# A change to a kernel

A Trainium2 kernel in raw Bass. Each change is traced through the code before it is run; then its result is given, and at the end why.

## The reference

~~~python
import numpy as np
import jax
import jax.numpy as jnp
def _softmax(x, axis=-1):
    return jax.nn.softmax(x, axis=axis)
def _gelu(x):
    return jax.nn.gelu(x, approximate=True)
def _silu(x):
    return jax.nn.silu(x)
def _sigmoid(x):
    return jax.nn.sigmoid(x)
def _layernorm(x, axis=-1, eps=1e-05):
    m = jnp.mean(x, axis=axis, keepdims=True)
    v = jnp.var(x, axis=axis, keepdims=True)
    return (x - m) / jnp.sqrt(v + eps)
def _scatter_add(tgt, idx, src, axis=0):
    return tgt.at[idx].add(src)
def _segment_sum(src, seg, n):
    return jax.ops.segment_sum(src, seg, n)
kernel_name = 'mk_seq_postln_d1_jaxref_r4_94fb8f'
def setup_inputs(seed: int=0):
    np.random.seed(seed)
    _w = jnp.asarray
    def _L0_attn_setup():
        import math
        import jax, jax.numpy as jnp
        import numpy as np
        N_EMBD = 256
        N_HEAD = 16
        NUM_BUCKETS = 32
        MAX_DISTANCE = 128
        def _relative_position_bucket(relative_position, num_buckets=NUM_BUCKETS, max_distance=MAX_DISTANCE):
            rp = -jnp.minimum(relative_position, 0)
            max_exact = num_buckets // 2
            is_small = rp < max_exact
            rp_large = max_exact + (jnp.log(rp.astype(jnp.float32) / max_exact + 1e-10) / math.log(max_distance / max_exact) * (num_buckets - max_exact)).astype(jnp.int32)
            rp_large = jnp.minimum(rp_large, num_buckets - 1)
            return jnp.where(is_small, rp, rp_large)
        key = jax.random.key(seed)
        ks = jax.random.split(key, 6)
        B, T, C = (4, 512, N_EMBD)
        s_in = 1.0 / math.sqrt(C)
        x = jax.random.normal(ks[0], (B, T, C), dtype=jnp.float32)
        W_attn = jax.random.normal(ks[1], (3 * C, C), dtype=jnp.float32) * s_in
        b_attn = jnp.zeros((3 * C,), dtype=jnp.float32)
        W_proj = jax.random.normal(ks[2], (C, C), dtype=jnp.float32) * s_in
        b_proj = jnp.zeros((C,), dtype=jnp.float32)
        rel_emb = jax.random.normal(ks[3], (NUM_BUCKETS, N_HEAD), dtype=jnp.float32) * 0.02
        return {'x': x, 'W_attn': W_attn, 'b_attn': b_attn, 'W_proj': W_proj, 'b_proj': b_proj, 'rel_emb': rel_emb}
    _L0_attn_in = _L0_attn_setup()
    def _L0_ffn_setup():
        import jax, jax.numpy as jnp
        import numpy as np
        D_MODEL = 256
        HIDDEN = 1024
        N_ROUTING = 2
        key = jax.random.key(seed)
        ks = jax.random.split(key, 10)
        s = 0.02
        x = jax.random.normal(ks[0], (4, 1024, D_MODEL), dtype=jnp.float32)
        gate_w = jax.random.normal(ks[1], (N_ROUTING, D_MODEL), dtype=jnp.float32) * s
        w1 = jax.random.normal(ks[2], (N_ROUTING, D_MODEL, HIDDEN), dtype=jnp.float32) * s
        b1 = jax.random.normal(ks[3], (N_ROUTING, HIDDEN), dtype=jnp.float32) * s
        w2 = jax.random.normal(ks[4], (N_ROUTING, HIDDEN, D_MODEL), dtype=jnp.float32) * s
        b2 = jax.random.normal(ks[5], (N_ROUTING, D_MODEL), dtype=jnp.float32) * s
        sw1 = jax.random.normal(ks[6], (D_MODEL, HIDDEN), dtype=jnp.float32) * s
        sb1 = jax.random.normal(ks[7], (HIDDEN,), dtype=jnp.float32) * s
        sw2 = jax.random.normal(ks[8], (HIDDEN, D_MODEL), dtype=jnp.float32) * s
        sb2 = jax.random.normal(ks[9], (D_MODEL,), dtype=jnp.float32) * s
        return {'x': x, 'gate_w': gate_w, 'w1': w1, 'b1': b1, 'w2': w2, 'b2': b2, 'sw1': sw1, 'sb1': sb1, 'sw2': sw2, 'sb2': sb2}
    _L0_ffn_in = _L0_ffn_setup()
    _d = {'L0_attn_x': _L0_attn_in['x'], 'L0_attn_W_attn': _L0_attn_in['W_attn'], 'L0_attn_b_attn': _L0_attn_in['b_attn'], 'L0_attn_W_proj': _L0_attn_in['W_proj'], 'L0_attn_b_proj': _L0_attn_in['b_proj'], 'L0_attn_rel_emb': _L0_attn_in['rel_emb'], 'L0_ffn_gate_w': _L0_ffn_in['gate_w'], 'L0_ffn_w1': _L0_ffn_in['w1'], 'L0_ffn_b1': _L0_ffn_in['b1'], 'L0_ffn_w2': _L0_ffn_in['w2'], 'L0_ffn_b2': _L0_ffn_in['b2'], 'L0_ffn_sw1': _L0_ffn_in['sw1'], 'L0_ffn_sb1': _L0_ffn_in['sb1'], 'L0_ffn_sw2': _L0_ffn_in['sw2'], 'L0_ffn_sb2': _L0_ffn_in['sb2']}
    _x0 = _d['L0_attn_x']
    _d['L0_attn_x'] = jax.random.normal(jax.random.fold_in(jax.random.key(seed), 1), (4, 1024, 256), dtype=_x0.dtype)
    del _x0
    return _d
def reference(L0_attn_x, L0_attn_W_attn, L0_attn_b_attn, L0_attn_W_proj, L0_attn_b_proj, L0_attn_rel_emb, L0_ffn_gate_w, L0_ffn_w1, L0_ffn_b1, L0_ffn_w2, L0_ffn_b2, L0_ffn_sw1, L0_ffn_sb1, L0_ffn_sw2, L0_ffn_sb2):
    def _L0_attn_ref(x, W_attn, b_attn, W_proj, b_proj, rel_emb):
        import math
        import jax, jax.numpy as jnp
        import numpy as np
        N_EMBD = 256
        N_HEAD = 16
        NUM_BUCKETS = 32
        MAX_DISTANCE = 128
        def _relative_position_bucket(relative_position, num_buckets=NUM_BUCKETS, max_distance=MAX_DISTANCE):
            rp = -jnp.minimum(relative_position, 0)
            max_exact = num_buckets // 2
            is_small = rp < max_exact
            rp_large = max_exact + (jnp.log(rp.astype(jnp.float32) / max_exact + 1e-10) / math.log(max_distance / max_exact) * (num_buckets - max_exact)).astype(jnp.int32)
            rp_large = jnp.minimum(rp_large, num_buckets - 1)
            return jnp.where(is_small, rp, rp_large)
        B, T, C = x.shape
        H = N_HEAD
        D = C // H
        qkv = x @ W_attn.T + b_attn
        q, k, v = jnp.split(qkv, 3, axis=-1)
        q = q.reshape(B, T, H, D).transpose(0, 2, 1, 3)
        k = k.reshape(B, T, H, D).transpose(0, 2, 1, 3)
        v = v.reshape(B, T, H, D).transpose(0, 2, 1, 3)
        pos = jnp.arange(T)
        rel_pos = pos[None, :] - pos[:, None]
        buckets = _relative_position_bucket(rel_pos)
        rel_bias = rel_emb[buckets]
        rel_bias = rel_bias.transpose(2, 0, 1)[None]
        att = jnp.einsum('bhqd,bhkd->bhqk', q, k) * (1.0 / math.sqrt(D))
        att = att + rel_bias
        causal = jnp.tril(jnp.ones((T, T), dtype=bool))
        att = jnp.where(causal[None, None], att, -jnp.inf)
        att = jax.nn.softmax(att, axis=-1)
        y = jnp.einsum('bhqk,bhkd->bhqd', att, v)
        y = y.transpose(0, 2, 1, 3).reshape(B, T, C)
        y = y @ W_proj.T + b_proj
        return y
    def _L0_ffn_ref(x, gate_w, w1, b1, w2, b2, sw1, sb1, sw2, sb2):
        import jax, jax.numpy as jnp
        import numpy as np
        D_MODEL = 256
        HIDDEN = 1024
        N_ROUTING = 2
        B, S, D = x.shape
        xf = x.reshape(-1, D)
        gate_scores = xf @ gate_w.T
        gate_probs = jax.nn.softmax(gate_scores, axis=-1)
        top1 = jnp.argmax(gate_probs, axis=-1)
        one_hot = jax.nn.one_hot(top1, N_ROUTING, dtype=xf.dtype)
        masked = xf[None, :, :] * one_hot.T[:, :, None]
        h = jax.nn.relu(jnp.einsum('end,edh->enh', masked, w1) + b1[:, None, :])
        expert_out = jnp.einsum('enh,ehd->end', h, w2) + b2[:, None, :]
        routing_output = expert_out.sum(axis=0)
        shared = jax.nn.relu(xf @ sw1 + sb1) @ sw2 + sb2
        return (routing_output + shared).reshape(B, S, D)
    x = L0_attn_x
    x = _layernorm(x + _L0_attn_ref(x, L0_attn_W_attn, L0_attn_b_attn, L0_attn_W_proj, L0_attn_b_proj, L0_attn_rel_emb), axis=-1)
    x = _layernorm(x + _L0_ffn_ref(x, L0_ffn_gate_w, L0_ffn_w1, L0_ffn_b1, L0_ffn_w2, L0_ffn_b2, L0_ffn_sw1, L0_ffn_sb1, L0_ffn_sw2, L0_ffn_sb2), axis=-1)
    return x
_drawn_inputs = setup_inputs
def setup_inputs(seed=0):
    import zlib
    import numpy as np
    out = dict(_drawn_inputs(seed))
    spreads = {'L0_attn_b_attn': (0.0, 0.1), 'L0_attn_b_proj': (0.0, 0.1)}
    factors = {'L0_attn_rel_emb': 25.859, 'L0_ffn_b1': 5.17, 'L0_ffn_sb1': 6.774, 'L0_ffn_sb2': 2.81}
    for name, (base, spread) in spreads.items():
        noise = np.random.default_rng([zlib.crc32(name.encode()), seed]).standard_normal(out[name].shape)
        drawn = base * np.exp(spread * noise) if base else spread * noise
        out[name] = jnp.asarray(drawn.astype(out[name].dtype))
    for name, factor in factors.items():
        out[name] = (out[name] * factor).astype(out[name].dtype)
    return out
~~~

## The kernel

This version passes the check below. Parts that the changes do not touch are left out, as marked.

~~~python
from contextlib import ExitStack
import numpy as np
import concourse.bass as bass
from concourse import mybir
F32 = mybir.dt.float32
F32R = mybir.dt.float32r
I32 = mybir.dt.int32
BF16 = mybir.dt.bfloat16
ALU = mybir.AluOpType
ACT = mybir.ActivationFunctionType
AX = mybir.AxisListType
P = 128
B, T, C = 4, 1024, 256
H, D = 16, 16
HID = 1024
E = 2
KC = C // P
TT = 512
NB = TT // P
TILES = B * T // TT
TPB = T // TT
HC = HID // P
UH = 4
UNITS = H // UH
KB = T // P
BUCKETS = 32
WIN = 2 * P
NPART = 2
STACK = 3 * D
GUARD = 2
KROWS = STACK + GUARD
ROWS_H = 64
EPS = 1e-5
ROW = C + 8
SLOTS_D = B * T + TT
EXP_TILES = TILES + 1
MASKED = -1.0e30
EXP_TOP = 72.0
EXP_BOTTOM = 65.0
NORM_SLACK = 1.015
SELF_SLACK = 0.01
# ... lines 42 to 50 stand in the diff
def output_pieces():
    summed, out = set(), []
    for s, blocks in enumerate(STEPS):
        pieces = []
        for half, j, q, w, col in blocks:
            at = q
            while at < q + w:
                end = at + P
                while end < q + w and ((half, end) in summed) == ((half, at) in summed):
                    end += P
                last = s + 1 == HALF_END[half] and (half, j) == [x[:2] for x in blocks if x[0] == half][-1] and end == q + w
                fresh = at == q and not any(x[0] == half for x in summed)
                pieces.append((half, j, at, end - at, col + at - q, fresh, last))
                at = end
            summed |= {(half, x) for x in range(q, q + w, P)}
        out.append(pieces)
    return out
PIECES = output_pieces()
PAIRS = UH // 2
SLOTS = 3
PBUFS = 6
ST_DMAS = 10
SKEW = 16
AP_UNITS = 2
def near(step):
    out = []
    for half, j, q, w, col in step:
        first = TT * half + q - P * j
        if first < WIN:
            out.append((col, min(w, WIN - first), first))
    return out
NEAR_STEPS = [s for s in range(NSTEP) if near(STEPS[s])]
def bucket_rows():
# ... lines 84 to 89 left out
    rows = np.zeros((BUCKETS, 3 * P), np.float32)
    rows[bucket, np.arange(3 * P)] += 1
    rows[BUCKETS - 1] -= 1
    return rows
def build(nc, x, w_attn, b_attn, w_proj, b_proj, rel_emb, gate_w, w1, b1, w2, b2, sw1, sb1, sw2, sb2,
          buckets, out):
    with ExitStack() as ctx:
# ... lines 97 to 110 left out
        slots = ctx.enter_context(nc.psum_tensor("slots", [P, SLOTS, 2, TT], F32))
        o_ps = ctx.enter_context(nc.psum_tensor("o_ps", [P, 2, TT], F32))
        xs_d = dram("xs_d", [SLOTS_D, ROW], F32)
        base_d = dram("base_d", [SLOTS_D, C], F32)
        pad_row = sb("pad_row", [P, ROW])
        TILE_BYTES = NB * ROW * 4
# ... lines 117 to 127 left out
        with ExitStack() as held:
# ... lines 129 to 138 left out
            first = project_in(nc, ctx, ready, slots, o_ps, ident, wp_hi, wp_lo, bp_row, v_all, shared_at, y_at, bias_t, wide, neg_guard, guard_fill, qk_d, guard_d, pad_row, rs_at,
                               k_st, v_st, q_first, st_ld, x_tiles, w_attn, b_attn, w_proj, b_proj, rel_emb, buckets)
            exact = exact_maxima(nc, ctx, ready, slots, o_ps, ident, bias_t, wide, qk_d, guard_d, q_first, st_ld, shared_at)
            heads = attend(nc, ctx, ready, slots, o_ps, v_all, bias_t, neg_guard, y_t, qk_d, guard_d, k_st, v_st,
                           [q_first, q_second], st_ld, shared_at, shared_w, shared_raw, sw1, sw2, tile, divide, rs_row,
                           xs_d, base_d, pad_row)
        ffn = feed_forward(nc, ctx, ready, slots, o_ps, ident, shared_w, shared_raw, shared_at, y_at, xs_d, base_d, pad_row,
# ... lines 146 to 177 left out
class Ready:
    def __init__(self, nc, keep):
# ... lines 180 to 188 left out
        self.pads = sem("pads_ready")
# ... lines 190 to 193 left out
def load_parts(sp, q_rows, k_rows, first, k_st, q_st, loaded):
    for side in range(2):
        at = ROWS_H * side
        heads = slice(first + side, first + side + UH - 1, 2)
# ... lines 198 to 201 left out
def unit_rows(qk_d, b, g):
    rows = qk_d.rearrange("b c n (d h) t -> b c (n d) h t", d=D)
    q_rows = rows[bass.ds(b, 1), g // 2].rearrange("o r h t -> (o r) h t")
    k_rows = rows[bass.ds(b, 1), KC + g // 2].rearrange("o r h t -> (o r) h t")
    return q_rows, k_rows, UH * (g % 2)
def load_guard(sp, guard_d, b, g, q_st, loaded):
    rows = guard_d[bass.ds(b, 1)].rearrange("o g h t -> (o g) h t")
    for side in range(2):
        at = ROWS_H * side + STACK
        heads = slice(UH * g + side, UH * g + side + UH - 1, 2)
        sp.dma_start(q_st[at:at + GUARD].bitcast(F32), rows[:, heads]).then_inc(loaded, 16)
# ... lines 213 to 228 left out
def project_in(nc, keep, ready, slots, o_ps, ident, wp_hi, wp_lo, bp_row, v_all, shared_at, y_at, bias_t, wide, neg_guard, guard_fill, qk_d, guard_d, pad_row, rs_at,
               k_st, v_st, q_first, st_ld, x_tiles, w_attn, b_attn, w_proj, b_proj, rel_emb, buckets):
    HG = H // KC
    with ExitStack() as ctx:
# ... lines 233 to 245 left out
        xt = [sb("xt_hi", [P, TPB, KC, TT], F32R), overlay(nc, "xt_lo", [P, TPB, KC, TT], F32R, rs_at)]
        NC = 2 * KC
        parts = overlay(nc, "parts", [P, 2, NC, NPART, TT], F32R, y_at)
        member = sb("member", [P, 32], BF16)
        squares = overlay(nc, "squares", [P, NC, TT], BF16, shared_at + 3 * quarter)
        selfs = overlay(nc, "selfs", [P, KC, TT], BF16, shared_at + 3 * quarter + NC * TT * 2)
# ... lines 252 to 254 left out
        tops = sb("tops", [1, 16])
# ... lines 256 to 284 left out
        def sync(sp):
# ... lines 286 to 299 left out
            def spread_bias():
                sp.wait_ge(dist_sb, 1)
                sp.dma_start(bias_rows.rearrange("p h x -> h p x"),
                             by_dist[:, :].unsqueeze(1).to_broadcast([H, SKEW, 3 * P])).then_inc(dist_out, 16)
# ... lines 304 to 308 left out
            def body(b, before, after):
                for t in range(TPB):
                    n = TPB * b + t
                    if after:
# ... lines 313 to 315 left out
                    if not before and t == 0:
                        spread_bias()
                    for c in range(NC):
                        dst = qk_d[bass.ds(b, 1), c, :, :, TT * t:TT * t + TT].rearrange("o n p t -> p (o n) t")
                        sp.wait_ge(low_ok, NC * n + c + 1)
                        sp.dma_start(dst, parts[:, t, c].bitcast(F32)).then_inc(stored[t], 16)
# ... lines 322 to 333 left out
            for part in range(GUARD):
# ... lines 335 to 337 left out
                sp.dma_start(guard_d[1:B, part].rearrange("b h t -> b (h t)").rearrange("b (p n) -> p b n", p=P),
                             src.unsqueeze(1).to_broadcast([P, B - 1, P])).then_inc(ready.guard_rows, 16)
        def gpsimd(pool):
# ... lines 341 to 350 left out
            pool.memset(pad_row[:, 0:C], 0.0).then_inc(ready.ones, 1)
            pool.memset(pad_row[:, C:ROW], float(B * T)).then_inc(ready.ones, 1)
            def body(b, before, after):
# ... lines 354 to 363 left out
            pool.wait_ge(bias_in, 16 * P // SKEW)
            pool.affine_select(out=bias_t[:, :, :], in_=bias_t[:, :, :], compare_op=ALU.is_ge, fill=MASKED,
                               base=0, pattern=[[0, H], [1, WIN]], channel_multiplier=-1).then_inc(bias_ok, 1)
            body(B - 1, True, False)
        def scalar(act):
            def high_x(n, t, waits):
                act.wait_ge(xt_ps, n + 1)
                if waits:
                    act.wait_ge(v_ps, n - 1)
                nc.scalar.activation(xt[0][:, t], slots[:, 0], ACT.Copy).then_inc(xt_h, 1)
            high_x(0, 0, False)
            for n in range(8):
                act.wait_ge(wt_ps, n + 1)
                nc.scalar.activation(order(high_of(n), n), as_kept(n), ACT.Copy, scale=scale_of(n)).then_inc(wt_hi, 1)
            act.wait_ge(qkb_ok, 2)
            def body(b, before, after):
                for t in range(TPB):
                    n = TPB * b + t
                    for c in range(NC):
                        if c == NC - 1 and (t + 1 < TPB or after):
                            high_x(n + 1, (t + 1) % TPB, t or before)
                        m = NC * n + c
                        act.wait_ge(qk_ps, m + 1)
                        if c == 0 and before:
                            act.wait_ge(stored[t], 16 * NC * b)
                            act.wait_ge(self_ok, KC * (n - 1))
                        nc.scalar.activation(parts[:, t, c, 0], slots[:, 1 + c // 2, c % 2], ACT.Identity,
                                             bias=qk_bias[:, c:c + 1]).then_inc(high_ok, 1)
                        if c == 0 and n:
                            act.wait_ge(norm_ps, n)
                        act.wait_ge(high_ok, m + 1)
                        nc.scalar.activation(squares[:, c], parts[:, t, c, 0].bitcast(F32), ACT.Square).then_inc(sq_ok, 1)
# ... lines 396 to 401 stand in the diff
            dve.wait_ge(member_ok, 1)
            dve.tensor_reduce(member[:, 0:HG], ident[:, :].rearrange("p (d h) -> p h d", h=HG), AX.X, ALU.max
                              ).then_inc(member_ok, 1)
            def take_norms(n):
                dve.wait_ge(norm_ps, n + 1)
                dve.tensor_reduce(top_norm[:, bass.ds(n, 1)], norm_bank, AX.X, ALU.max).then_inc(normed, 1)
                dve.tensor_reduce(low_self[:, bass.ds(n, 1)], self_bank, AX.X, ALU.min).then_inc(normed, 1)
            def low_x(n, t):
                dve.wait_ge(xt_h, n + 1)
                dve.tensor_tensor(xt[1][:, t], slots[:, 0], xt[0][:, t].bitcast(F32), ALU.subtract).then_inc(xt_l, 1)
            def low_w(n):
                dve.wait_ge(wt_hi, n + 1)
                if n >= KC:
                    dve.tensor_tensor(order(low_of(n), n), as_kept(n), order(high_of(n), n).bitcast(F32), ALU.subtract
                                      ).then_inc(wt_lo, 1)
                    return
                for k in range(KC):
                    ins = dve.scalar_tensor_tensor(order(low_of(n), n)[:, k], as_kept(n)[:, k], scale_of(n),
                                                   order(high_of(n), n)[:, k].bitcast(F32), ALU.mult, ALU.subtract)
                ins.then_inc(wt_lo, 1)
            low_x(0, 0)
            for n in range(6):
                low_w(n)
            dve.wait_ge(ld_small, 16 * 5)
            dve.tensor_copy(qkb_perm[:, :].rearrange("n (d h) -> n d h", h=HG),
                            qkb_row[:, :].rearrange("n (h d) -> n d h", h=HG)).then_inc(perm_ok, 1)
            low_w(6)
            low_w(7)
            dve.wait_ge(qkb_ps, 1)
            dve.tensor_copy(qk_bias[:, :], o_ps[:, 1, 0:2 * KC]).then_inc(qkb_ok, 1)
            dve.wait_ge(qkb_ok, 1)
            dve.tensor_scalar(qk_bias[:, 0:KC], qk_bias[:, 0:KC], float(D) ** -0.5, None, ALU.mult).then_inc(qkb_ok, 1)
# ... lines 434 to 439 left out
            def keep_v(n, bank):
                dve.wait_ge(v_ps, n + 1)
                dve.tensor_tensor(v_all[:, bass.ds(NB * n, NB), :], bank.rearrange("p a (k c) -> p (a k) c", c=C),
                                  bv_row[:, :].unsqueeze(1).to_broadcast([P, NB, C]), ALU.add).then_inc(v_ev, 1)
            def body(b, before, after):
                for t in range(TPB):
                    n = TPB * b + t
                    for c in range(NC):
                        if c == 0 and n:
                            take_norms(n - 1)
                        if c == NC - 2 and (t + 1 < TPB or after):
# ... lines 451 to 454 left out
                    if after:
# ... lines 456 to 462 left out
            def value(i):
                return tops[:, i:i + 1]
# ... lines 465 to 489 left out
            everywhere = neg_guard[:, 0:1].to_broadcast([P, P])
# ... lines 491 to 495 left out
        def tensor(pe):
# ... lines 497 to 541 left out
            def body(b, before, after):
                for t in range(TPB):
                    n = TPB * b + t
                    pe.wait_ge(xt_l, n + 1)
                    for c in range(NC):
                        if c == 1 and (t or before):
                            norms(n - 1)
                        if t or before:
# ... lines 550 to 559 left out
                    elif after:
                        turn.b = b + 1
                        turn(n + 1, 0)
                    if not after:
# ... lines 564 to 579 left out
            pe.matmul(slots[:, 0, 0, 0:1], one_row[:, :], tops[:, 12:13], start=True, stop=True).then_inc(guard_ps, 1)
        return Stage(sync, gpsimd, scalar, vector, tensor)
def exact_maxima(nc, keep, ready, slots, o_ps, ident, bias_t, wide, qk_d, guard_d, q_first, st_ld, shared_at):
    HG = H // KC
    STEPS_C = HG * KB
    PARTS_DMAS = 8
    with ExitStack() as ctx:
# ... lines 587 to 599 left out
        def sync(sp):
            rows = qk_d.rearrange("b c n (d h) t -> b c (n d) h t", h=HG)
            sp.wait_ge(ready.wide, 1)
            with sp.If(sp.value_load(wide[:, :], min_val=0, max_val=1) != 0):
# ... lines 604 to 606 left out
                with sp.Fori(0, B) as b:
                    with sp.Fori(0, KC) as c:
                        q_rows = rows[bass.ds(b, 1), bass.ds(c, 1)].rearrange("o e r h t -> (o e r) h t")
                        k_rows = rows[bass.ds(b, 1), bass.ds(KC + c, 1)].rearrange("o e r h t -> (o e r) h t")
# ... lines 611 to 620 left out
        def vector(dve):
            dve.wait_ge(ready.wide, 1)
            with dve.If(dve.value_load(wide[:, :], min_val=0, max_val=1) != 0):
# ... lines 624 to 630 left out
                with dve.Fori(0, B) as b:
                    with dve.Fori(0, KC) as c:
                        for h in range(HG):
                            for qb in range(KB):
# ... lines 635 to 638 left out
                                width = P * (qb + 1) - first
# ... lines 640 to 642 left out
                                dve.tensor_tensor(row[:, first:first + width], row[:, first:first + width],
                                                  bias_q[:, bass.ds(c * HG + h, 1), WIN - width:WIN].rearrange("p o x -> p (o x)"),
# ... lines 645 to 656 left out
        def tensor(pe):
            pe.wait_ge(ready.wide, 1)
            with pe.If(pe.value_load(wide[:, :], min_val=0, max_val=1) != 0):
# ... lines 660 to 673 left out
                with pe.Fori(0, B) as b:
                    with pe.Fori(0, KC) as c:
                        for h in range(HG):
                            if h % UH == 0:
                                pe.wait_ge(all_ld, 16 * PARTS_DMAS * (2 * (KC * b + c) + h // UH + 1))
                            for qb in range(KB):
                                k = KB * h + qb
                                pe.wait_ge(maxed, STEPS_C * (KC * b + c) + k + 1)
                                for a in range(qb // NB + 1):
                                    w = min(P * (qb + 1) - TT * a, TT)
                                    at = ROWS_H * (h % 2)
                                    ins = pe.matmul(slots[:, k % 2, a, 0:w],
                                                    q_all[at:at + STACK, h % UH // 2, P * qb:P * qb + P],
                                                    k_all[at:at + STACK, h % UH // 2, TT * a:TT * a + w],
                                                    start=True, stop=True)
                                ins.then_inc(scored, 1)
                    pe.wait_ge(maxed, KC * STEPS_C * (b + 1) + 2)
                    pe.wait_ge(neg_ok, b + 1)
                    pe.transpose(o_ps[:, 0, 0:P], most[:, :], ident[:, :]).then_inc(most_ps, 1)
                pe.wait_ge(neg_ok, B + 1)
                pe.wait_ge(neg_out, 16 * GUARD * (B + 1) + 32)
        return Stage(sync, idle, idle, vector, tensor)
def attend(nc, keep, ready, slots, o_ps, v_all, bias_t, neg_guard, y_t, qk_d, guard_d, k_st, v_st, q_st, st_ld, shared_at,
           shared_w, shared_raw, sw1, sw2, tile, divide, rs_row, xs_d, base_d, pad_row):
    with ExitStack() as ctx:
        def sb(name, shape, dt=F32):
            return ctx.enter_context(nc.sbuf_tensor(name, shape, dt))
        def sem(name):
            return keep.enter_context(nc.semaphore(name))
        probs = sb("probs", [P, PBUFS, 2, TT])
        o_sb = overlay(nc, "o_sb", [P, UNITS, T], F32, shared_at)
        sums, rsums = divide.sums, divide.rsums
        rsum_d = nc.dram_tensor("rsum_d", [UH, UNITS, T], F32, kind="Internal").ap()
        ones_ok = ready.ones; v_in = sem("v_in")
        s_ps = sem("s_ps"); biased = sem("biased"); exped = sem("exped"); pv_read = ready.outputs; o_ev = sem("o_ev")
        sum_in = sem("sum_in")
        rsum_ok = sem("rsum_ok"); rs_out = sem("rs_out")
        sw_ld = sem("sw_ld"); sw_high = sem("sw_high"); sw_low = ready.shared_low
        SU = NSTEP * PAIRS
# ... lines 713 to 719 stand in the diff
            sp.dma_start(rsum_d.rearrange("j g (k q) -> (j g k) q", q=P), rsums[:, :]).then_inc(rs_out, 16)
            sp.wait_ge(rs_out, 16 * (b + 1))
            sp.wait_ge(y_norm, b + 1)
            for j in range(UH):
                for g2 in range(2):
                    base = D * (UH * g2 + j)
                    sp.dma_start(rs_row[base:base + D], rsum_d[j, g2::2, :].partition_broadcast(D)
                                 ).then_inc(rs_in, 16)
        def sync(sp):
            def load_stacks(b, g):
                buf = g % 2
                if g >= 2:
                    sp.wait_ge(s_ps, SB * b + SU * (g - 1))
                elif not (isinstance(b, int) and b == 0):
                    sp.wait_ge(s_ps, SB * b - SU * (1 - g))
                if g == AP_UNITS and b == 0:
                    sp.wait_ge(ready.guard_rows, 32 * GUARD)
                load_parts(sp, *unit_rows(qk_d, b, g), k_st[:, buf], q_st[buf], st_ld[buf])
                load_guard(sp, guard_d, b, g, q_st[buf], st_ld[buf])
            def move_unit(b, g):
                dst = sp.snap(b * T) if not isinstance(b, int) else b * T
                sp.wait_ge(o_ev, 2 * (UNITS * b + g + 1))
                for j in range(UH):
                    base = D * (UH * (g % 2) + j)
                    sp.dma_start(y_t[base:base + D, g // 2, bass.ds(dst, T)], o_sb[32 * j:32 * j + D, g, :]
                                 ).then_inc(y_out[g], 16)
            def move_sums(b):
                sp.wait_ge(o_ev, 2 * UNITS * (b + 1))
                for j in range(UH):
                    sp.dma_start(sums[UNITS * KB * j:UNITS * KB * (j + 1), :],
                                 o_sb[32 * j + D:32 * j + D + 1].rearrange("o g (k q) -> o (g k) q", q=P)
                                 ).then_inc(sum_in, 16)
            for t in range(TPB):
                sp.wait_ge(ready.stored[t], 16 * 2 * KC * B)
            load_stacks(0, 1)
            sp.wait_ge(ready.norms, TILES)
            for i, src in enumerate((sw1, sw2)):
# ... lines 757 to 782 stand in the diff
                else:
                    sp.wait_ge(v_in, UNITS * B)
                    tile.load_x(sp, 0)
                    tile.load_x(sp, 1)
            batches(sp, B - 1, body)
            move_sums(B - 1)
            move_unit(B - 1, UNITS - 1)
        def sync_end(sp):
            spread_sums(sp, B - 1)
        def gpsimd(pool):
            pool.sem_inc(y_norm, 1)
            tile.load_b1(pool)
            def body(b, before, after):
                if before:
                    divide.batch(pool, b - 1)
            batches(pool, B - 1, body)
            pool.wait_ge(v_in, UNITS * B)
            pool.wait_ge(y_norm, 2)
            tile.first_high_y(pool)
            tile.residual(pool, 0)
            tile.low_y(pool, 0)
            tile.residual(pool, 1)
        def scalar(act):
            act.wait_ge(ready.guard, 1)
            def body(b, before, after):
                for g in range(UNITS):
                    for s in range(NSTEP):
                        w = sum(x_[3] for x_ in STEPS[s])
                        for pair in range(PAIRS):
                            k = SU * g + PAIRS * s + pair
                            if s in NEAR_STEPS:
                                act.wait_ge(biased, NEAR_U * (UNITS * b + g) + PAIRS * NEAR_STEPS.index(s) + pair + 1)
                            else:
                                act.wait_ge(s_ps, SB * b + k + 1)
                            if k >= PBUFS or before:
                                act.wait_ge(pv_read, SB * b + k - PBUFS + 1)
                            dst, src = probs[:, k % PBUFS, :, 0:w], slots[:, k % SLOTS, :, 0:w]
                            if before or g >= AP_UNITS:
                                nc.scalar.activation(dst, src, ACT.Exp).then_inc(exped, 1)
                            else:
                                nc.scalar.activation(dst, src, ACT.Exp, bias=neg_guard[:, 0:1]).then_inc(exped, 1)
# ... lines 824 to 827 left out
                act.wait_ge(y_out[g], 16 * UH * B)
            act.wait_ge(sum_in, 16 * UH * B)
            nc.scalar.activation(shared_w[0][:, 0], shared_raw[:, 0], ACT.Copy).then_inc(sw_high, 1)
            tile.high_x1(act, 0, NB)
            nc.scalar.activation(shared_w[0][:, 1], shared_raw[:, 1], ACT.Copy).then_inc(sw_high, 1)
        def vector(dve):
            def load_v(b, g):
                src = v_all[:, bass.ds(KB * b, KB), UH * D * g:UH * D * (g + 1)]
                dve.tensor_copy(v_st[:, g, :, :, 0:D], src.rearrange("p k (h d) -> p k h d", d=D)).then_inc(v_in, 1)
            def evacuate(b, g, half):
                dve.wait_ge(pv_read, SB * b + SU * g + PAIRS * HALF_END[half])
                if half == 0 and not (isinstance(b, int) and b == 0):
                    dve.wait_ge(y_out[g], 16 * UH * b)
                    dve.wait_ge(sum_in, 16 * UH * b)
                dve.tensor_copy(o_sb[:, g, TT * half:TT * half + TT], o_ps[:, half]).then_inc(o_ev, 1)
            def invert(b):
                dve.wait_ge(sum_in, 16 * UH * (b + 1))
                dve.wait_ge(y_norm, b + 1)
                dve.reciprocal(rsums[:, :], sums[:, :]).then_inc(rsum_ok, 1)
            def shared_low(i):
                dve.wait_ge(sw_high, i + 1)
                dve.tensor_tensor(shared_w[1][:, i], shared_raw[:, i], shared_w[0][:, i].bitcast(F32), ALU.subtract
                                  ).then_inc(sw_low, 1)
            dve.wait_ge(ready.bias, 1)
            def between(b, g, s, pair, before, after):
                if (s, pair) == (0, 1) and not before and g == 0:
                    dve.wait_ge(ready.v, TPB)
                    load_v(0, 0)
                if (s, pair) == EVAC1:
                    if g >= 1:
                        evacuate(b, g - 1, 1)
                    elif before:
                        evacuate(b - 1, UNITS - 1, 1)
# ... lines 861 to 874 stand in the diff
                    for s in range(NSTEP):
                        if s in NEAR_STEPS:
                            for pair in range(PAIRS):
                                k = SU * g + PAIRS * s + pair
                                dve.wait_ge(s_ps, SB * b + k + 1)
                                h0 = UH * g + 2 * pair
                                for col, w, first in near(STEPS[s]):
                                    tile = slots[:, k % SLOTS, :, col:col + w]
                                    ins = dve.tensor_tensor(tile, tile, bias_t[:, h0:h0 + 2, first:first + w], ALU.add)
                                ins.then_inc(biased, 1)
                                between(b, g, s, pair, before, after)
                        else:
                            for pair in range(PAIRS):
                                between(b, g, s, pair, before, after)
            batches(dve, B - 1, body)
            evacuate(B - 1, UNITS - 1, 1)
            tile.norm1(dve, 0)
            invert(B - 1)
            tile.norm1_end(dve, 0)
            shared_low(0)
            tile.low_x1(dve, 0, NB)
            shared_low(1)
        def tensor(pe):
            def scores(b, i, pair, first):
                g, s = i // NSTEP, i % NSTEP
                buf = g % 2
                k = PAIRS * i + pair
                if s == 0 and pair == 0:
                    pe.wait_ge(st_ld[buf], 16 * ST_DMAS * (2 * b + g // 2 + 1))
                if k >= SLOTS:
                    pe.wait_ge(exped, SB * b + k - SLOTS + 1)
                elif not first:
                    last = max(x_ for x_ in range(SB) if x_ % SLOTS == k)
                    pe.wait_ge(exped, SB * b - SB + last + 1)
                for half, j, q, w, col in STEPS[s]:
                    q0 = TT * half + q
                    for h in range(2):
                        at = ROWS_H * h
                        ins = pe.matmul(slots[:, k % SLOTS, h, col:col + w],
                                        k_st[at:at + KROWS, buf, pair, P * j:P * j + P],
                                        q_st[buf][at:at + KROWS, pair, q0:q0 + w], start=True, stop=True)
                ins.then_inc(s_ps, 1)
            def outputs(b, i, before):
                g, s = i // NSTEP, i % NSTEP
                k = PAIRS * i
                pieces = PIECES[s]
                if s == 0:
                    if i == 0 and not before:
# ... lines 923 to 925 left out
                for i2, (half, j, q, w, col, first, last) in enumerate(pieces):
                    if first and (before or g):
# ... lines 928 to 939 left out
            def ahead(b, i, pair, before, after):
                n = UNITS * NSTEP
                if i < n:
                    scores(b, i, pair, not before)
                elif after:
                    scores(b + 1, i - n, pair, False)
            def body(b, before, after):
                for i in range(UNITS * NSTEP):
                    for pair in range(PAIRS):
                        ahead(b, i + 2, pair, before, after)
                    outputs(b, i, before)
# ... lines 951 to 979 left out
def tile_steps(nc, ctx, slots, ident, y_t, wp_hi, wp_lo, bp_row, work_at, TILE_BYTES, x_tiles, b1_d, divide):
# ... lines 981 to 987 left out
    x1 = [place(f"x1_{i}", 1 + i, [P, NB, ROW], F32) for i in range(2)]
    base = place("base", 3, [P, NB, C], F32)[:, :, :]
    yh, yl, xt_hi, xt_lo = (place(name, 4 + i, [P, KC, TT], F32R)[:, :, :]
                            for i, name in enumerate(("yh", "yl", "x1t_hi", "x1t_lo")))
    xs_sb = [place(f"xs_sb{i}", 4 + i, [P, NB, ROW], F32) for i in range(2)]
# ... lines 993 to 1014 left out
    def residual(pool, t):
        pool.wait_ge(x_ld2[t % 2], 16 * (t // 2 + 1))
        pool.tensor_tensor(x_sb[t % 2], x_sb[t % 2], bp_row[:, :].unsqueeze(1).to_broadcast([P, NB, C]), ALU.add).then_inc(xb_ok, 1)
    def first_high_y(pool):
        pool.tensor_copy(yh, y_t[:, :, 0:TT]).then_inc(yh_ok, 1)
# ... lines 1020 to 1022 left out
    def high_y(act, t):
        act.wait_ge(proj_ps, t)
        if t * TT == (B - 1) * T:
# ... lines 1026 to 1118 left out
def feed_forward(nc, ctx, ready, slots, o_ps, ident, shared_w, shared_raw, shared_at, y_at, xs_d, base_d, pad_row, out_rows, gate_w,
# ... lines 1120 to 1145 left out
    h_f = sb("h_f", [P, 2, TT]); h_hi = sb("h_hi", [P, 3, TT], F32R); h_lo = sb("h_lo", [P, 3, TT], F32R)
# ... lines 1147 to 1154 left out
    second = sb("second", [1, EXP_TILES]); row_f = sb("row_f", [1, EXP_TILES]); full = sb("full", [1, 2])
    expert_i = sb("expert_i", [1, EXP_TILES], I32)
    row_i = sb("row_i", [1, EXP_TILES], I32)
# ... lines 1158 to 1179 left out
    LAST_U = TILES + EXP_TILES - 1
# ... lines 1181 to 1202 left out
    def cols(t):
        return slice(NB * t, NB * t + NB)
    def sync_start(sp):
        sp.wait_ge(ready.outputs, NSTEP * PAIRS * UNITS * B)
# ... lines 1207 to 1211 left out
    def sync(sp):
        for n in range(E * 4):
# ... lines 1214 to 1217 left out
            else:
                src = w2[e][TT * (k - 2):TT * (k - 2) + TT, :].rearrange("(k p) c -> p k c", p=P)
# ... lines 1220 to 1230 left out
        def load_rows(j):
            nk = blocks(FIRST + j)
            src = xs_d[bass.ds(rows_of(j), P * nk)].rearrange("(k p) c -> p k c", p=P)
            sp.dma_start(xs_sb[j % 2][:, 0:nk, :], src).then_inc(xs_ld[j % 2], 16)
        def load_base(j):
            nk = blocks(FIRST + j)
            src = base_d[bass.ds(rows_of(j), P * nk)].rearrange("(k p) c -> p k c", p=P)
# ... lines 1238 to 1250 left out
        load_base(0)
        load_base(1)
        for j in range(EXP_TILES - 2):
            sp.wait_ge(xt_ps2, FIRST + j + 1)
            sp.wait_ge(id_ok, j + 1)
            load_rows(j + 2)
            sp.wait_ge(l1_ps, HC * (FIRST + j + 1))
            load_weights(j + 2)
            sp.wait_ge(acc_ok, NB * (FIRST + j + 1))
            load_base(j + 2)
        sp.wait_ge(out_done, 16 * (NB * TILES + blocks(LAST_U)))
    def gpsimd(pool):
        tile.low_y(pool, 1)
        pool.wait_ge(ready.outputs, NSTEP * PAIRS * UNITS * B)
        pool.memset(every_m[:, :], 1.0).then_inc(made, 1)
        pool.wait_ge(made, 1)
        pool.affine_select(out=before_m[:, :], in_=every_m[:, :], compare_op=ALU.is_gt, fill=0.0, base=0,
                           pattern=[[1, P]], channel_multiplier=-1).then_inc(made, 1)
        pool.iota(token_id[:, :], pattern=[[P, TILES * NB]], base=0, channel_multiplier=1,
                  allow_small_or_imprecise_dtypes=True).then_inc(made, 1)
        pool.iota(tile_start[:, :], pattern=[[TT, TILES]], base=TT // 2, channel_multiplier=0,
                  allow_small_or_imprecise_dtypes=True).then_inc(made, 1)
        for i in range(2):
            pool.memset(x1[i][:, :, C + 1:ROW], 0.0).then_inc(made, 1)
        def scatter(rows, src, t, done):
            for k in range(NB):
                pool.indirect_dma_start(rows[:, :], bass.IndirectOffsetOnAxis(slot_i[:, t % 2, k:k + 1], 0),
                                        src[:, k, :], None).then_inc(done, 16)
        def put_base(t):
            pool.wait_ge(acc_ok, NB * (t + 1))
            scatter(base_d, base, t, bs_done)
        def put_rows(t):
            pool.wait_ge(slot_ok, t + 1)
            pool.wait_ge(id_col, t + 1)
            if t == 0:
                pool.wait_ge(made, 6)
                pool.wait_ge(ready.pads, 32 * EXP_TILES)
            scatter(xs_d, x1[t % 2], t, xs_done[t % 2])
        def own_b1(j, e):
            pool.tensor_copy(b1_cur[:, j % 2, :], b1_c[:, bass.ds(1 + e, 1), :].rearrange("p o k -> p (o k)")
                             ).then_inc(b1_ok, 1)
        divide.batch(pool, B - 1)
        for t in range(LAST_T):
            if t:
                put_base(t - 1)
            if t + 2 < TILES:
                tile.residual(pool, t + 2)
            put_rows(t)
        put_rows(LAST_T)
        put_base(LAST_T - 1)
        pool.wait_ge(route_ok, 2)
        pool.wait_ge(tile.ld_b1, 16 * M)
        expert = [pool.value_load(expert_i[0:1, j:j + 1], min_val=0, max_val=1) for j in range(2)]
        for j in range(2):
            own_b1(j, expert[j])
        put_base(LAST_T)
        def put_out(j):
            for k in range(blocks(FIRST + j)):
                if j == EXP_TILES - 1 or k == 0:
                    pool.wait_ge(o_ok, NB * j + (k + 1 if j == EXP_TILES - 1 else NB))
                pool.indirect_dma_start(out_rows[:, :], bass.IndirectOffsetOnAxis(id_i[:, j % 2, k:k + 1], 0),
                                        o_out[:, k, :], None, bounds_check=B * T - 1, oob_is_err=False
                                        ).then_inc(out_done, 16)
        pool.wait_ge(const_ok, 1)
        for j in range(EXP_TILES):
            if j < 2:
                e = expert[j]
            else:
                e = pool.value_load(expert_i[0:1, j:j + 1], min_val=0, max_val=1)
                pool.wait_ge(hf_ok, HC * (FIRST + j - 1))
                own_b1(j, e)
            pool.wait_ge(xs_ld[j % 2], 16 * (j // 2 + 1))
            if j >= 2:
# ... lines 1324 to 1327 left out
            pool.tensor_tensor(bs_sb[j % 2][:, 0:nk, :], bs_sb[j % 2][:, 0:nk, :],
                               other_row[:, bass.ds(e, 1), :].to_broadcast([P, nk, C]), ALU.add).then_inc(bs_ok, 1)
            if j:
                put_out(j - 1)
        put_out(EXP_TILES - 1)
    def scalar(act):
# ... lines 1334 to 1337 left out
        def root2_last(k):
            act.wait_ge(mv2_ok, NB * (EXP_TILES - 1) + k + 1)
# ... lines 1340 to 1373 left out
    def vector(dve):
# ... lines 1375 to 1404 left out
        def place(t):
# ... lines 1406 to 1410 left out
            if t == LAST_T:
# ... lines 1412 to 1414 left out
                halved = second[:, TILES:EXP_TILES]
# ... lines 1416 to 1419 left out
                dve.tensor_scalar(full[:, 1:2], full[:, 0:1], -float(TT), float(TT * TILES), ALU.mult, ALU.add
# ... lines 1421 to 1423 left out
                dve.scalar_tensor_tensor(row_f[:, 0:TILES], second[:, 0:TILES], float(TT), tile_start[:, :], ALU.mult, ALU.add
                                         ).then_inc(first_ok, 1)
                dve.wait_ge(first_ok, 7)
                dve.tensor_scalar(row_f[:, 0:TILES], row_f[:, 0:TILES], -float(TT // 2), None, ALU.add).then_inc(first_ok, 1)
                dve.scalar_tensor_tensor(row_f[:, TILES:EXP_TILES], halved, float(TT // 2), full[:, 1:2], ALU.mult, ALU.add
# ... lines 1429 to 1473 left out
        def finish():
            j = EXP_TILES - 1
# ... lines 1476 to 1539 left out
    def tensor(pe):
        def constants():
# ... lines 1542 to 1544 left out
            for e in range(E):
                for k in range(HC):
                    for i, (a, w) in enumerate(PRODUCTS):
                        ins = pe.matmul(slots[:, 1, e, 0:C],
                                        (rb_hi, rb_lo)[a][:, e, k:k + 1].to_broadcast([P, P]),
# ... lines 1550 to 1638 left out
def token(t):
    return bass.ds(t * TT, TT)
# ... lines 1641 to 1658 left out
~~~

## The check

Each version is built for the chip and then run in the instruction-level simulator with its race detector on. The run must end, and the outputs must be finite and agree with the reference within bounds. A version can fail by a data race, a semaphore race, a deadlock, NaN or inf, wrong values, a read of memory that it has not written, or a refusal by the build. The simulator fills memory that was never written with NaN and refuses most reads of bytes that still belong to an earlier tile.

## Change 1, to the kernel above

~~~diff
--- before.py
+++ after.py
@@ -42,9 +42,10 @@
 WHOLE = [[(half, j, 0, TT, 0) for j in range(KB) if P * j <= TT * half] for half in range(TPB)]
 WIDE, MIDDLE, NARROW = ([(half, NB * half + i, P * i, TT - P * i, col) for half in range(TPB)]
                         for i, col in ((1, 0), (2, 0), (3, TT - P)))
-STEPS = [[x] for x in WHOLE[0]] + [[WIDE[0], NARROW[0]]]
-STEPS += [[MIDDLE[0], MIDDLE[1][:4] + (TT // 2,)]]
-STEPS += [[x] for x in WHOLE[1]] + [[WIDE[1], NARROW[1]]]
+FAR_LEFT, FAR_RIGHT = ((1, 0, q, TT // 2, TT // 2) for q in (0, TT // 2))
+STEPS = [[WHOLE[1][1]], [WHOLE[1][3]], [WHOLE[1][2]]] + [[x] for x in WHOLE[0]]
+STEPS += [[WIDE[0], NARROW[0]], [WIDE[1], NARROW[1]]]
+STEPS += [[MIDDLE[0], FAR_LEFT], [WHOLE[1][4]], [MIDDLE[1], FAR_RIGHT]]
 NSTEP = len(STEPS)
 HALF_END = [max(s for s in range(NSTEP) if any(x[0] == half for x in STEPS[s])) + 1 for half in range(TPB)]
 HALF_START = [min(s for s in range(NSTEP) if any(x[0] == half for x in STEPS[s])) for half in range(TPB)]
@@ -396,6 +397,7 @@
             batches(act, B - 1, body)
             act.wait_ge(wide_ok, 5)
             nc.scalar.activation(tops[:, 5:6], tops[:, 4:5], ACT.Sqrt).then_inc(root_ok, 1)
+            nc.scalar.activation(tops[:, 14:15], tops[:, 4:5], ACT.Exp, scale=-1.0)
         def vector(dve):
             dve.memset(member[:, :], 0.0).then_inc(member_ok, 1)
             dve.wait_ge(ident_ok, 1)
@@ -713,7 +715,7 @@
         SB = SU * UNITS
         NEAR_U = len(NEAR_STEPS) * PAIRS
         HG = H // KC
-        EVAC1, EVAC0, EVAC0_FIRST, REST, INVERT = (1, 1), (4, 0), (5, 1), (3, 1), (5, 0)
+        EVAC1, EVAC0, REST, INVERT = (1, 1), (NSTEP - 1, 1), (3, 1), (0, 1)
         y_out, rs_in, y_norm = divide.y_out, divide.rs_in, divide.y_norm
         def spread_sums(sp, b):
             sp.wait_ge(rsum_ok, b + 1)
@@ -757,26 +759,34 @@
                 sp.dma_start(shared_raw[:, i].rearrange("p (k c) -> p k c", c=src.shape[1]),
                              src.rearrange("(k p) c -> p k c", p=P)).then_inc(sw_ld, 16)
             def put_pads(n):
-                rows = slice(TT * n, TT * n + TT)
-                sp.dma_start(xs_d[rows].rearrange("(k p) c -> p k c", p=P),
-                             pad_row[:, :].unsqueeze(1).to_broadcast([P, NB, ROW])).then_inc(ready.pads, 16)
-                sp.dma_start(base_d[rows].rearrange("(k p) c -> p k c", p=P),
-                             pad_row[:, 0:C].unsqueeze(1).to_broadcast([P, NB, C])).then_inc(ready.pads, 16)
+                for dst, width in ((xs_d, ROW), (base_d, C)):
+                    if n:
+                        sp.wait_ge(ready.pads, 32)
+                        lines = dst.rearrange("(n a r) c -> n a (r c)", n=EXP_TILES, a=16)
+                        sp.dma_start(lines[n], lines[0]).then_inc(ready.pads, 16)
+                    else:
+                        sp.dma_start(dst[0:TT].rearrange("(k p) c -> p k c", p=P),
+                                     pad_row[:, 0:width].unsqueeze(1).to_broadcast([P, NB, width])).then_inc(ready.pads, 16)
             sp.wait_ge(ones_ok, 3)
             def body(b, before, after):
                 if before:
                     move_sums(b - 1)
                     move_unit(b - 1, UNITS - 1)
+                load_stacks(b, 2)
+                if before:
                     spread_sums(sp, b - 1)
-                load_stacks(b, 2)
-                if after:
-                    for n in range(EXP_TILES * b // (B - 1), EXP_TILES * (b + 1) // (B - 1)):
-                        put_pads(n)
+                pads = range(EXP_TILES * b // (B - 1), EXP_TILES * (b + 1) // (B - 1)) if after else ()
+                for n in pads[0:1]:
+                    put_pads(n)
                 move_unit(b, 0)
                 load_stacks(b, 3)
+                for n in pads[1:2]:
+                    put_pads(n)
                 move_unit(b, 1)
                 if after:
                     load_stacks(b + 1, 0)
+                for n in pads[2:]:
+                    put_pads(n)
                 move_unit(b, 2)
                 if after:
                     load_stacks(b + 1, 1)
@@ -861,14 +871,14 @@
                     else:
                         for g_ in range(1, UNITS):
                             load_v(0, g_)
-                if (s, pair) == (EVAC0 if g else EVAC0_FIRST):
+                if (s, pair) == EVAC0:
                     evacuate(b, g, 0)
                 if (s, pair) == REST:
                     if g >= 1 and after:
                         load_v(b + 1, g - 1)
                     if g == 0 and before:
                         load_v(b, UNITS - 1)
-                if (s, pair) == INVERT and g == 0 and before:
+                if (s, pair) == INVERT and g == 1 and before:
                     invert(b - 1)
             def body(b, before, after):
                 for g in range(UNITS):
~~~

### Trace

1. Hunks in order.
 - `STEPS`: reordered, and the block (1,0) is cut into `FAR_LEFT` and `FAR_RIGHT`. This changes `HALF_END`, `HALF_START`, `PIECES`, `NEAR_STEPS`, the use of `slots`/`o_ps`, and the counts on `biased`.
 - Scalar: an added Exp from `tops[:, 4:5]` to `tops[:, 14:15]`, with no increment.
 - Constants: `EVAC0` moves to (8,1) for all units, `INVERT` to (0,1), and `EVAC0_FIRST` goes.
 - Sync: `put_pads` copies DRAM to DRAM for n>0, the pads are spread out, and `spread_sums` comes after `load_stacks(b, 2)`.
 - Vector: `EVAC0` for every g, and `invert` at g==1.

2. Coverage of the new steps, with TT=512 and P=128:
 - s0 (1,1), s1 (1,3), s2 (1,2), s3 (0,0), all 512 wide.
 - s4 (0,1,128,384) + (0,3,384,128).
 - s5 (1,5,128,384) + (1,7,384,128).
 - s6 (0,2,256,256) + (1,0,0,256) at col 256.
 - s7 (1,4) 512 wide.
 - s8 (1,6,256,256) + (1,0,256,256) at col 256.

 Half 0 has keys 0..3 and half 1 has keys 0..7, each causal column once. Every step fills columns 0..511, so `w = sum(x_[3] ...)` is 512 and reads only written columns. NSTEP stays 9, so SU=18 and SB=72. The coverage closes.

3. Do the accumulation flags survive? For half 1, `fresh` falls on s0, width 512; for half 0 on s3, width 512. After those, `summed` holds every column of the half, so no later piece splits. HALF_END becomes [7, 9]. `last` for half 0 is (0,2) in s6, ending at 512. For half 1 in s8 the last block's key is (1,0), and `FAR_RIGHT` ends at 512; (1,6) does not match. The Trainium skill (PSUM) says `first_mm` clears a whole bank in the written quadrants. Here each half is its own 2 KiB bank and its first matmul spans it, so no other partial sum is cleared. Closed by `fresh = at == q and not any(...)`.

4. Is the bias still added wherever it is needed? first = 512·half + q − 128·j. s0 gives 384 and s2 gives 256, so neither is near. s1 gives 128, so (0,128,128). s3, s4, s5, s6, s7 and s8 each have a block with first 0. `FAR_LEFT` gives 512 and `FAR_RIGHT` 768, not near. At s2 the least distance is 256−127=129, in the last bucket, which `rows[BUCKETS - 1] -= 1` has removed. The causal triangles all sit at first 0. NEAR_STEPS=[1,3,4,5,6,7,8], NEAR_U=14. Vector makes one `biased` increment per pair of a near step, and scalar's target `NEAR_U * (UNITS * b + g) + PAIRS * NEAR_STEPS.index(s) + pair + 1` uses the same list. The values and counts agree.

5. Half 1 now starts at s0 of a unit, while unit g−1's half 1 is evacuated at (1,1) of unit g. Does that make a cycle? With i0=9g, PE issues scores(i0+2) and then outputs(i0).
 - Scores(i0+2) pair 1 has k=2·i0+5 and waits `exped` ≥ 2·i0+3, which is Exp of s1 pair 0. That needs the bias add of s1 pair 0, before EVAC1 in Vector's order.
 - Vector at s1 pair 1 needs score 2·i0+3, issued before outputs(i0−1).
 - EVAC1 then waits `pv_read` at 72b+18(g−1)+18, the end of outputs(i0−1), already issued.
 - The Exps of s1 need `pv_read` only up to 2·i0−2, also from earlier outputs.

 So the evacuation can run before outputs(i0), and there is no cycle.

6. EVAC0 at (8,1) waits `pv_read` ≥ 72b+18g+14, the outputs of s6. Vector first needs the scores of s8, which PE issues at i=9g+6 ahead of outputs(9g+6). Scores(9g+8) pair 1 waits for Exp of s7 pair 0, whose bias add precedes. The s6 outputs need only s6 Exps. No cycle. The next unit writes half 0 at s3, after this evacuation in Vector's order, so the PE can wait without blocking it.

 The order of `o_ev` remains (g,0),(g,1),(g+1,0), which is what `move_unit`'s `2 * (UNITS * b + g + 1)` counts. The exact wait under `if first and (before or g):` is left out; the printed order it depends on has not changed. A form keyed to the half carries over.

7. Can o_sb be overwritten early? For b>0, half 0 waits `y_out[g]` ≥ 64b and `sum_in` ≥ 64b. `move_sums(b - 1)` waits `o_ev` 8b, whose last increment is at (1,1) of g=0, well before (8,1). That SP command comes first in body(b). Closed, with no blocking.

8. `REST` at (3,1) loads v_st[g−1] after EVAC1 at (1,1) has waited for all outputs of that unit. For b=0, g=0, `load_v(0, 0)` at (0,1) no longer waits on a score, as s0 is not near. Its source is guarded by `dve.wait_ge(ready.v, TPB)`; its destination's first reader is PE's outputs(0), whose waits at i==0 are left out. The printed destination is columns 0:D only. No conflicting printed access exists.

9. `invert(b-1)` at g=1 (0,1): it waits `sum_in` 64b and `y_norm` b. Does SP reach the needed commands? SP order in body(1): move_sums(0), move_unit(0,3), load_stacks(1,2), which waits s_ps 72+18=90, then spread_sums(0) waiting rsum_ok 1. Score 90 is s8 of unit (1,0), needing no invert. Vector then finishes unit 0, with EVAC0 fed by move_sums(0), and meets invert at s0 of unit 1 with no score wait. Unit 1's stacks were loaded in body(0). PE unit 3 needs load_stacks(1,3) after move_unit(1,0), whose evacuation is at (1,1) of unit 1. It proceeds. The next overwrite of `sums`, move_sums(1), waits o_ev 16, after invert(0) in Vector's order. The last trip b=3 is alike, and invert(3) remains in the tail.

10. Pads: EXP_TILES=9, B−1=3, so three tiles per batch, slices [0:1], [1:2], [2:] covering all nine. b was already used in a `range` under `after`. n=0 writes rows 0..511 of both arrays, +32. For n≥1, `sp.wait_ge(ready.pads, 32)` comes before the copy. Can other increments meet the first such wait? Only the two n=0 DMAs precede it, and both are needed for 32; later waits repeat a value already met on SP. The Trainium skill (DMA) demands exactly this completion wait for a DMA that reads what another wrote. Total 9·32=288 matches `32 * EXP_TILES`.

 Shape: 4608 = 9·16·32, so a line is [16, 8448] or [16, 8192] fp32, contiguous, equal on both sides, sixteen outer rows. Legal.

 Scatters into xs_d wait 288 in put_rows(0); base_d's first scatter comes later on the pool queue. So the copies' reads of rows 0..511 are over before they change.

11. The added Exp: [1,1] at partition 0, reading tops column 4, which `act.wait_ge(wide_ok, 5)` guards for the Sqrt in front. Sqrt takes it as a non-negative product, so exp(−x) is finite. Column 14 is inside [1,16]. Lines 465 to 489 are left out, so another user of column 14 is not visible; printed users are 4, 5 and 12. The result is not read on any printed line. Whether tops' bytes are reused in attend by `probs`, the printed allocation there, depends on allocations in left-out lines. A use by the conditional exact stage cannot be placed from the printed lines.

12. Weighing: no printed line yields a fault. The riskiest new access is PE's s0 write into o_ps bank 1 while unit g−1's half 1 is being evacuated; the `if first and (before or g):` branch together with EVAC1's position before any dependent wait closes it. Next is the DRAM copy of pads, closed by `sp.wait_ge(ready.pads, 32)`. Residual risk lies in the unseen wait and in the unsignalled tops write. The forecast is a pass.

Verdict before the run: it passes the check (chance of passing: 86 in 100).

### Result

The version passed the check. It also gave the right result on a Trainium2 chip.

## Why change 1 passed

A near version produced NaN or inf:

~~~text
NonfiniteError: base_d has 15104 nan elements, 11.5234375%
~~~

From that version to this one:

~~~diff
--- before.py
+++ after.py
@@ -760,12 +760,12 @@
                              src.rearrange("(k p) c -> p k c", p=P)).then_inc(sw_ld, 16)
             def put_pads(n):
-                if n == 0:
-                    sp.dma_start(xs_d[0:TT].rearrange("(k p) c -> p k c", p=P),
-                                 pad_row[:, :].unsqueeze(1).to_broadcast([P, NB, ROW])).then_inc(ready.pads, 16)
-                else:
-                    sp.wait_ge(ready.pads, 16)
-                    lines = xs_d.rearrange("(n r) c -> n (r c)", n=EXP_TILES)
-                    sp.dma_start(lines[n].rearrange("(a x) -> a x", a=16),
-                                 lines[0].rearrange("(a x) -> a x", a=16)).then_inc(ready.pads, 16)
+                for dst, width in ((xs_d, ROW), (base_d, C)):
+                    if n:
+                        sp.wait_ge(ready.pads, 32)
+                        lines = dst.rearrange("(n a r) c -> n a (r c)", n=EXP_TILES, a=16)
+                        sp.dma_start(lines[n], lines[0]).then_inc(ready.pads, 16)
+                    else:
+                        sp.dma_start(dst[0:TT].rearrange("(k p) c -> p k c", p=P),
+                                     pad_row[:, 0:width].unsqueeze(1).to_broadcast([P, NB, width])).then_inc(ready.pads, 16)
             sp.wait_ge(ones_ok, 3)
             def body(b, before, after):
@@ -776,12 +776,16 @@
                 if before:
                     spread_sums(sp, b - 1)
-                if after:
-                    for n in range(EXP_TILES * b // (B - 1), EXP_TILES * (b + 1) // (B - 1)):
-                        put_pads(n)
+                pads = range(EXP_TILES * b // (B - 1), EXP_TILES * (b + 1) // (B - 1)) if after else ()
+                for n in pads[0:1]:
+                    put_pads(n)
                 move_unit(b, 0)
                 load_stacks(b, 3)
+                for n in pads[1:2]:
+                    put_pads(n)
                 move_unit(b, 1)
                 if after:
                     load_stacks(b + 1, 0)
+                for n in pads[2:]:
+                    put_pads(n)
                 move_unit(b, 2)
                 if after:
@@ -1291,5 +1295,5 @@
             if t == 0:
                 pool.wait_ge(made, 6)
-                pool.wait_ge(ready.pads, 16 * EXP_TILES)
+                pool.wait_ge(ready.pads, 32 * EXP_TILES)
             scatter(xs_d, x1[t % 2], t, xs_done[t % 2])
         def own_b1(j, e):
~~~

The place that could most easily break is the pad fill of `base_d`. There are 4096 tokens but `SLOTS_D` is 4608, so 512 slots get no token from `scatter(base_d, ...)`. `load_base` reads whole blocks of rows back, pad slots included. Those rows must hold something finite first.

The line that keeps this right is `for dst, width in ((xs_d, ROW), (base_d, C)):`. It seeds rows 0 to 511 of both arrays from `pad_row` and copies them to the other eight tiles. `sp.wait_ge(ready.pads, 32)` lands both seeds before any copy, and `ready.pads` at `32 * EXP_TILES` = 288 precedes the first scatter.

The near version's `put_pads` wrote `xs_d` only. Its message counts 15104 NaN elements, 11.5234375% of 131072, which is 512 rows of 256: 59 whole rows of one 512-row access never written, likely the `load_base` read of one tile. The deciding rule, that unwritten memory is NaN, comes from the check; the rows come from the code. The DMA page requires the completion wait between the seed and its copy.

The trace in hindsight. Step 10 decided it: both arrays, nine tiles, the wait for 32 and the total 288 all recount. It does not say why `base_d` must be filled, namely that 512 slots get no token. Steps 2 to 9 recount: `HALF_END` [7, 9], `NEAR_U` 14, `s_ps` 90, `o_ev` 16. Step 11 guesses: "non-negative product" and the reuse of `tops` by `probs` rest on left-out lines. Steps 6 and 8 also lean on left-out waits at the first output pieces. The pass settles these doubts for the simulator; the chip gave the right result, which does not prove each ordering there.

To carry over. When a padded DRAM buffer's fill is rewritten, check that every array later read in whole tiles is still filled over all its tiles, and that a copy from a seed tile waits for that seed's full completion count.
